# A change to a kernel

A Trainium2 kernel in Tile for eight cores. Each change is traced through the code before it is run; then its result is given, and at the end why.

## The inputs

From the reference program:

~~~python
kernel_name = 'mk_adj_resnorm_d4_adj_r2_82d9f9'
~~~

The reference program's inputs, by name, type and shape, before any split over the cores:

~~~text
x: bfloat16 [4096, 64]
adj: bfloat16 [4096, 4096]
L0_gnn_weight: bfloat16 [64, 64]
L0_gnn_bias: bfloat16 [64]
L1_gnn_W1: bfloat16 [64, 64]
L1_gnn_wih1: bfloat16 [192, 64]
L1_gnn_whh1: bfloat16 [192, 64]
L1_gnn_bih1: bfloat16 [192]
L1_gnn_bhh1: bfloat16 [192]
L1_gnn_W2: bfloat16 [64, 64]
L1_gnn_wih2: bfloat16 [192, 64]
L1_gnn_whh2: bfloat16 [192, 64]
L1_gnn_bih2: bfloat16 [192]
L1_gnn_bhh2: bfloat16 [192]
L2_gnn_W: bfloat16 [64, 64]
L3_gnn_W: bfloat16 [64, 128]
~~~

## The kernel

This version passes the check below.

~~~python
import ml_dtypes
import numpy as np
import concourse.bass as bass
import concourse.tile as tile
from concourse import mybir
DT = mybir.dt
ALU = mybir.AluOpType
AF = mybir.ActivationFunctionType
AX = mybir.AxisListType
ET = mybir.EngineType
NB = 8
CUT = 100.0
EPS = 1e-5
def input_shard_spec():
    return {"adj": (("core_a", "core_b", "hbm"), None)}
def kernel(tc, ins, outs):
    nc = tc.nc
    bf, f32, i16 = DT.bfloat16, DT.float32, DT.int16
    x, adj = ins["x"], ins["adj"]
    out = outs[0]
    pe = nc.tensor
    eye = np.eye(128, dtype=np.float32)
    tri = np.zeros((128, 128), dtype=np.float32)
    for p in range(128):
        tri[p, :p] = -128.0
    own = 128.0 * CUT * eye
    cen = np.kron(np.eye(2), np.eye(64) - 1.0 / 64.0).astype(np.float32)
    sel = np.zeros((128, 640), dtype=np.float32)
    for row, slot in ((0, 0), (1, 1), (2, 3), (3, 0), (4, 1), (5, 4)):
        sel[row, 128 * slot : 128 * slot + 128] = 1.0
    consts_np = np.concatenate(
        [tri + own, -128.0 - tri - own, eye, cen, sel], axis=1
    ).astype(ml_dtypes.bfloat16)
    consts_d = nc.inline_tensor(consts_np, name="consts_np")
    with (
        tc.sbuf_pool(name="big", bufs=1) as big,
        tc.sbuf_pool(name="l0", bufs=6) as l0,
        tc.sbuf_pool(name="l0m", bufs=8) as l0m,
        tc.sbuf_pool(name="lw", bufs=2) as lw,
        tc.psum_pool(name="ps", bufs=1) as psp,
    ):
        banks = [psp.tile([128, 512], f32, name=f"bank{i}") for i in range(8)]
        consts = big.tile([128, 1152], bf, name="consts")
        triw = consts[:, 0:128]
        lowu = consts[:, 128:256]
        ident = consts[:, 256:384]
        cenw = consts[:, 384:512]
        selw = consts[:, 512:1152]
        onesw = big.tile([128, 128], bf, name="onesw")
        nc.vector.memset(onesw[:], -128.0)
        nc.scalar.preload_act_table(AF.Abs_reciprocal_sqrt)
        xall = big.tile([128, NB, 4, 64], bf, name="xall")
        adjT = [big.tile([128, 4, 512], bf, name=f"adjT{a}") for a in range(NB)]
        sync_order = tc.manual_schedule(engines={ET.SP})
        sync_order.__enter__()
        nc.scalar.dma_start(out=consts[:, 0:256], in_=consts_d[:, 0:256])
        def load_adj(a, lo=0, hi=4):
            nc.sync.dma_start_transpose(
                out=adjT[a][:, lo:hi, :], in_=adj[:, 512 * a + 128 * lo : 512 * a + 128 * hi]
            )
        load_adj(7, 2, 4)
        load_adj(7, 0, 2)
        for a in (6, 5, 4, 3):
            load_adj(a)
        def load_x(lo):
            nc.sync.dma_start(
                out=xall[:, lo : lo + 4],
                in_=x[512 * lo : 512 * lo + 2048, :].rearrange("(a t p) f -> p a t f", a=4, p=128),
            )
        xown = big.tile([128, 4, 64], bf, name="xown")
        pid = nc.scalar.partition_id()
        zt = big.tile([128, 512], bf, name="zt")
        nc.vector.memset(zt[:], 0.0)
        ones32 = big.tile([128, 32], bf, name="ones32")
        nc.vector.memset(ones32[:], 1.0)
        epst = big.tile([128, 1], f32, name="epst")
        nc.vector.memset(epst[:], EPS)
        mhalf = big.tile([128, 1], f32, name="mhalf")
        nc.vector.memset(mhalf[:], -0.5)
        gath = [[big.tile([128, NB, 64], bf, name=f"gath{k}{t}")[:] for t in range(4)] for k in range(4)]
        gout = big.tile([128, NB, 256], bf, name="gout")
        def bd_load(name, n, src):
            t = big.tile([128, n, 128], bf, name=name)
            nc.gpsimd.memset(t[:], 0.0)
            for h in range(2):
                s = slice(64 * h, 64 * h + 64)
                nc.sync.dma_start(out=t[s, :, s], in_=src)
            return t
        load_x(4)
        load_adj(2)
        load_adj(1)
        load_x(0)
        load_adj(0)
        nc.sync.dma_start(out=consts[:, 256:1152], in_=consts_d[:, 256:1152])
        one = lambda w: w[:, :].unsqueeze(1)
        gru_in = []
        w0 = bd_load("w0", 1, one(ins["L0_gnn_weight"]))
        b0 = big.tile([128, 1], f32, name="b0")
        b0r = big.tile([128, 1], bf, name="b0r")
        nc.sync.dma_start(
            out=b0r[:], in_=ins["L0_gnn_bias"][:].rearrange("(o f) -> o f", o=1).to_broadcast([2, 64])
        )
        for k in (1, 2):
            wd = bd_load(f"W{k}", 1, one(ins[f"L1_gnn_W{k}"]))
            wih = bd_load(f"wih{k}", 3, ins[f"L1_gnn_wih{k}"][:, :].rearrange("(g o) f -> o g f", g=3))
            whh = bd_load(f"whh{k}", 3, ins[f"L1_gnn_whh{k}"][:, :].rearrange("(g o) f -> o g f", g=3))
            bt = big.tile([128, 2, 64], bf, name=f"bt{k}")
            nc.gpsimd.memset(bt[:], 0.0)
            for i, nm in ((0, "bih"), (3, "bhh")):
                nc.sync.dma_start(
                    out=bt[i : i + 3, :, :],
                    in_=ins[f"L1_gnn_{nm}{k}"][:].rearrange("(g f) -> g f", g=3).unsqueeze(1).to_broadcast([3, 2, 64]),
                )
            gru_in.append((wd, wih, whh, bt))
        pick_s = big.tile([128, 132], f32, name="pick_s")
        nc.gpsimd.tensor_copy(pick_s[:, 0:4], ident[:, 0::32])
        nc.gpsimd.tensor_copy(pick_s[:, 4:], ident)
        w2 = bd_load("w2", 1, one(ins["L2_gnn_W"]))
        w3 = bd_load("w3", 2, ins["L3_gnn_W"][:, :].rearrange("o (s f) -> o s f", s=2))
        sync_order.__exit__(None, None, None)
        def bview(i, n):
            return banks[i][:].bitcast(bf)[:, 0:n]
        def mm(o, lhsT, rhs, start, stop):
            pe.matmul(o, lhsT=lhsT, rhs=rhs, start=start, stop=stop, skip_group_check=True)
        def mm2(o, lhsT, rhs, start, stop):
            for h in range(2):
                half_cols = slice(64 * h, 64 * h + 64)
                mm(o[half_cols, :], lhsT[:, half_cols], rhs, start, stop)
        def tile_of(name, n):
            return big.tile([128, n], bf, name=name)
        w0T, w0c, w2T, w2c, w3c = (tile_of(n, w) for n, w in (("w0T", 128), ("w0c", 128), ("w2T", 128), ("w2c", 128), ("w3c", 256)))
        def tposes(ps, srcs):
            for g, src in enumerate(srcs):
                pe.transpose(ps[:, 128 * g : 128 * g + 128], src, ident)
        gru = []
        for k in range(2):
            gru.append({n: tile_of(f"{n}{k}", w) for n, w in (("wihT", 384), ("wh", 384), ("WT", 128), ("wi", 384))})
            gru[k]["bt"] = gru_in[k][3]
        def g3(t):
            return [t[:, g, :] for g in range(3)]
        vl, M, S2, A1, W = {}, {}, {}, {}, {}
        agg0 = banks[5][:, 0:256]
        CH = (0, 1, 2, 3)
        def mask(k, p=None):
            a = NB - 1 - k
            if k not in M:
                M[k] = l0m.tile([128, 4, 512], bf, name="m")
                S2[k] = l0.tile([128, 2, 512], bf, name="s2")
                W[k] = l0.tile([128, 4, 512], i16, name="w")
            sl = slice(0, 4) if p is None else slice(2 * p, 2 * p + 2)
            nc.vector.tensor_scalar(M[k][:, sl, :], adjT[a][:, sl, :], 0.0, None, op0=ALU.not_equal)
        def sums(k, p=None):
            m = M[k]
            if p is None and k > 3:
                nc.vector.tensor_tensor(S2[k][:], m[:, 0::2, :], m[:, 1::2, :], op=ALU.add)
            else:
                for q in (1, 0):
                    if p is None or p == q:
                        nc.vector.tensor_tensor(S2[k][:, q, :], m[:, 2 * q, :], m[:, 2 * q + 1, :], op=ALU.add)
            if p != 0:
                A1[k] = S2[k][:, 1, :]
                if k:
                    t = l0.tile([128, 512], bf, name="a1")
                    nc.vector.tensor_tensor(t[:], vl[k][:], S2[k][:, 1, :], op=ALU.add)
                    A1[k] = t[:]
            if p != 1 and k < NB - 1:
                vl[k + 1] = l0.tile([128, 512], bf, name="vl")
                nc.vector.tensor_tensor(vl[k + 1][:], A1[k], S2[k][:, 0, :], op=ALU.add)
        def relu(k, t, ch):
            nc.scalar.activation(W[k][:, t, :], ch, AF.Relu)
        def first(k, p):
            ch, t = banks[CH[(2 * k + 1 - p) % 4]][:], 2 * p + 1
            v = (vl[k][:] if k else None) if p else A1[k]
            if v is not None:
                mm2(ch, onesw[:], v, True, False)
            mm2(ch, triw, M[k][:, t, :], v is None, True)
            relu(k, t, ch)
        def second(k, p):
            ch, t = banks[CH[(2 * k + 1 - p) % 4]][:], 2 * p
            mm2(ch, lowu, M[k][:, t + 1, :], False, False)
            mm2(ch, triw, M[k][:, t, :], False, True)
            relu(k, t, ch)
        def agg(k, ts=(3, 2, 1, 0)):
            a = NB - 1 - k
            for t in ts:
                for h in range(2):
                    mm(
                        agg0[64 * h : 64 * h + 64, :].rearrange("q (c n) -> q c n", c=2), xall[:, a, t, :],
                        W[k][:, t, :].bitcast(bf).rearrange("p (c h n) -> p h c n", c=2, h=2)[:, h],
                        k == 0 and t == 3, k == NB - 1 and t == 0,
                    )
        xoT = big.tile([128, 256], bf, name="xoT")
        def own_feat():
            nc.vector.tensor_copy(b0[:], b0r[:])
            xown2 = xown[:].rearrange("p (c h) f -> p c (h f)", c=2)
            for c in range(2):
                mm2(banks[6][:, 128 * c : 128 * c + 128], xown2[:, c, :], ident, True, True)
            mm2(banks[4][:, 0:128], w0[:, 0, :], ident, True, True)
            nc.vector.tensor_scalar(xoT[:], banks[6][:, 0:256], b0[:], None, op0=ALU.add)
            nc.vector.tensor_copy(w0T[:], banks[4][:, 0:128])
        DPS, SCR = 7, 5
        left = [(a, t) for a in reversed(range(NB)) for t in reversed(range(4))]
        def fill(n):
            for _ in range(min(n, len(left))):
                a, t = left.pop(0)
                for g in range(4):
                    pe.matmul(
                        banks[DPS][32 * g : 32 * g + 32, 0:128], lhsT=ones32[:],
                        rhs=adjT[a][:, t, 128 * g : 128 * g + 128], start=(a, t) == (NB - 1, 3), stop=not left,
                        skip_group_check=True, tile_position=(0, 32 * g),
                    )
        pe_pool = tc.manual_schedule(engines={ET.PE, ET.Pool})
        pe_pool.__enter__()
        with tc.manual_schedule(engines={ET.Activation, ET.DVE}):
            def warm(n):
                for _ in range(n):
                    mm(banks[6][:], zt[:, 0:128], zt[:], True, True)
            warm(6)
            mask(0, 1)
            sums(0, 1)
            mask(0, 0)
            sums(0, 0)
            first(0, 1)
            first(0, 0)
            second(0, 1)
            nc.scalar.dma_start(
                out=xown[:], in_=x[bass.ds(pid * 512, 512), :].rearrange("(t p) f -> p t f", t=4)
            )
            mask(1, 1)
            mask(1, 0)
            sums(1)
            fill(4)
            for k in range(1, NB):
                first(k, 1)
                second(k - 1, 0)
                if k == 1:
                    fill(4)
                if k + 1 < NB:
                    if k < 3:
                        mask(k + 1, 1)
                        mask(k + 1, 0)
                    else:
                        mask(k + 1)
                    sums(k + 1)
                first(k, 0)
                second(k, 1)
                if k == 4:
                    for q in range(3):
                        agg(q)
                elif k > 4:
                    agg(k - 2)
            own_feat()
            second(7, 0)
            agg(6)
            mm2(banks[4][:, 128:256], w0T[:], cenw, True, True)
            nc.scalar.copy(w0c[:], banks[4][:, 128:256])
            agg(7)
        PN, TF, GT, AG = (4, 6), (4, 6), (2, 3), (0, 1)
        cs = [slice(0, 128), slice(128, 256)]
        late_order = tc.manual_schedule(engines={ET.Activation, ET.DVE})
        late_order.__enter__()
        with tc.collective(
            replica_groups=[list(range(8))],
            shared_outs=[g for gg in gath for g in gg] + [gout[:]],
            sems=19,
        ) as cc:
            def idle(n):
                for _ in range(n):
                    mm2(banks[SCR][:], zt[:, 0:128], zt[:], True, True)
            def pn(c, h):
                return banks[PN[h]][:, 64 * c : 64 * c + 64]
            def pn_mm(c, lhsT, w, start, stop):
                for h in range(2):
                    mm2(pn(c, h), lhsT, w[:, 64 * h : 64 * h + 64], start, stop)
            def tf(c, i=0):
                return banks[TF[c]][:, 256 + 128 * i : 384 + 128 * i]
            def gt(c, i):
                return banks[GT[c]][:, 128 * i : 128 * i + 128]
            def ag(c):
                return banks[AG[c]][:, 0:128]
            def node(name):
                return big.tile([128, 2, 128], bf, name=name)
            def feat(name):
                return big.tile([128, 256], bf, name=name)
            def tmp(name, c, dt=bf):
                return lw.tile([128, 128], dt, name=f"{name}{c}")
            def half(o, h):
                return o[:, 64 * h : 64 * h + 64]
            def square(c, h, st):
                sq = lw.tile([128, 64], bf, name=f"sq{c}{h}")
                nc.scalar.activation(sq[:], pn(c, h), AF.Square, scale=0.125, accum_out=st[:, h : h + 1])
            def rsqrt(rs, st):
                nc.scalar.activation(rs, st, AF.Abs_reciprocal_sqrt, bias=epst[:])
            def send(k, t, payload):
                cc.remote_dma_broadcast_einops(
                    gath[k][t], payload, remote_sem=cc.sems[4 * k + t], repeat="R p f -> S p R f"
                )
            def norm_send(k, c, o):
                st, var, six, rs = (
                    lw.tile([128, n], f32, name=f"{nm}{c}") for nm, n in (("st", 1), ("var", 2), ("six", 6), ("rs", 2))
                )
                nc.vector.bn_stats(six[:], pn(c, 1))
                nc.vector.bn_aggr(var[:], six[:])
                square(c, 0, st)
                rsqrt(rs[:, 0:1], st[:])
                nc.vector.tensor_scalar(half(o, 0), pn(c, 0), rs[:, 0:1], None, op0=ALU.mult)
                send(k, 2 * c, half(o, 0))
                rsqrt(rs[:, 1:2], var[:, 1:2])
                nc.scalar.activation(half(o, 1), pn(c, 1), AF.Identity, scale=rs[:, 1:2])
                send(k, 2 * c + 1, half(o, 1))
            def recv(k, ts=range(4)):
                for t in ts:
                    cc.wait_inc(cc.sems[4 * k + t], 16, acquire=[gath[k][t]])
            def spmm(k, t, c, start=False, stop=False):
                for a in range(NB):
                    for h in range(2):
                        lo = 256 * c + (h if k == 3 else 128 * h)
                        nodes = slice(lo, 256 * c + 256, 2) if k == 3 else slice(lo, lo + 128)
                        mm(
                            ag(c)[64 * h : 64 * h + 64, :], gath[k][t][:, a, :], adjT[a][:, t, nodes],
                            start and a == 0, stop and a == NB - 1,
                        )
            def to_feat(c, pairs):
                for i, (src, dst) in enumerate(pairs):
                    mm2(tf(c, i), src[:, c, :], ident, True, True)
                    (nc.vector.tensor_copy if c else nc.scalar.copy)(dst[:, cs[c]], tf(c, i))
            scale0 = float(2.0 ** (127 - CUT))
            agg0s = [tmp("agg0s", c) for c in range(2)]
            nc.vector.tensor_scalar_mul(agg0s[0][:], agg0[:, cs[0]], scale0)
            nc.scalar.mul(agg0s[1][:], agg0[:, cs[1]], scale0)
            x1, x1T = node("x1"), feat("x1T")
            pn_mm(0, xoT[:, cs[0]], cenw, True, False)
            pn_mm(1, xoT[:, cs[1]], cenw, False, False)
            fill(5)
            for c in range(2):
                pn_mm(c, agg0s[c][:], w0c[:], False, True)
            for c in range(2):
                norm_send(0, c, x1[:, c, :])
            recv(0)
            nc.scalar.preload_act_table(AF.Sigmoid)
            def prep(k):
                wd, wih, whh, _ = gru_in[k]
                tposes(bview(SCR, 896), g3(whh) + [wd[:, 0, :]] + g3(wih))
            def prep_copies(k):
                g = gru[k]
                nc.vector.tensor_copy(g["WT"][:], bview(SCR, 512)[:, 384:512])
                nc.vector.tensor_copy(g["wihT"][:], bview(SCR, 896)[:, 512:896])
                nc.vector.tensor_copy(g["wh"][:], bview(SCR, 384))
            def prep_wi(k):
                mm2(banks[SCR][:, 0:384], gru[k]["WT"][:], gru[k]["wihT"][:], True, True)
                nc.scalar.copy(gru[k]["wi"][:], banks[SCR][:, 0:384])
            prep(0)
            prep_copies(0)
            def gn(c, i):
                return banks[AG[c]][:, 128 + 128 * i : 256 + 128 * i]
            def biases(k, c):
                bias = gru[k]["bt"][:].rearrange("o h f -> o (h f)")
                mm2(banks[GT[c]][:, 0:256], bias, selw[:, 0:256], True, False)
                mm2(banks[AG[c]][:, 0:384], bias, selw[:, 256:640], True, False)
            def gru_pre(k, c, hT):
                g = gru[k]
                for o, j in ((gt(c, 0), 0), (gt(c, 1), 1), (gn(c, 1), 2)):
                    mm2(o, g["wh"][:, 128 * j : 128 * j + 128], hT[:, cs[c]], False, j == 2)
            def gate_mm(k, c, j, ags):
                o = (gt(c, 0), gt(c, 1), gn(c, 0))[j]
                mm2(o, gru[k]["wi"][:, 128 * j : 128 * j + 128], ags[:], False, True)
            def gru_layer(k, hT, work):
                ags, r, z, omz, t1, t2, zx, n, t3 = (
                    [tmp(nm, c, dt) for c in range(2)]
                    for nm, dt in (
                        ("ags", bf), ("r", f32), ("z", bf), ("omz", bf), ("t1", f32), ("t2", f32), ("zx", bf),
                        ("n", bf), ("t3", bf),
                    )
                )
                def gates(c, between=None):
                    gate_mm(k, c, 0, ags[c])
                    if between:
                        between()
                    gate_mm(k, c, 1, ags[c])
                    gate_mm(k, c, 2, ags[c])
                    nc.scalar.activation(r[c][:], gt(c, 0), AF.Sigmoid)
                    nc.scalar.activation(z[c][:], gt(c, 1), AF.Sigmoid)
                    nc.scalar.activation(omz[c][:], gt(c, 1), AF.Sigmoid, scale=-1.0)
                def mul1(c):
                    nc.vector.tensor_tensor(t1[c][:], r[c][:], gn(c, 1), op=ALU.mult)
                def add2(c):
                    nc.vector.tensor_tensor(t2[c][:], t1[c][:], gn(c, 0), op=ALU.add)
                    nc.scalar.activation(n[c][:], t2[c][:], AF.Tanh)
                def mulz(c):
                    (nc.vector if c else nc.gpsimd).tensor_tensor(zx[c][:], z[c][:], hT[:, cs[c]], op=ALU.mult)
                def mul3(c):
                    nc.vector.tensor_tensor(t3[c][:], omz[c][:], n[c][:], op=ALU.mult)
                if k == 0:
                    spmm(k, 0, 0)
                spmm(k, 1, 0)
                work(0)
                spmm(k, 0, 1)
                work(1)
                gru_pre(k, 0, hT)
                spmm(k, 2, 0)
                gru_pre(k, 1, hT)
                work("b")
                spmm(k, 3, 0, stop=True)
                nc.vector.tensor_copy(ags[0][:], ag(0))
                spmm(k, 1, 1)
                gates(0)
                mulz(0)
                spmm(k, 2, 1)
                spmm(k, 3, 1, stop=True)
                mul1(0)
                add2(0)
                nc.vector.tensor_copy(ags[1][:], ag(1))
                work("c")
                mul3(0)
                if k == 0:
                    pn_mm(0, zx[0][:], ident, True, False)
                    gates(1, lambda: pn_mm(0, t3[0][:], ident, False, True))
                else:
                    gates(1)
                work("d")
                yield t3[0], zx[0], lambda: mul1(1), lambda: add2(1)
                mulz(1)
                work("e")
                mul3(1)
                if k == 0:
                    pn_mm(1, zx[1][:], ident, True, False)
                    pn_mm(1, t3[1][:], ident, False, True)
                yield t3[1], zx[1], None, None
            def work_a(i):
                if i in (0, 1):
                    to_feat(i, [(x1, x1T)])
                elif i == "b":
                    prep_wi(0)
                elif i == "c":
                    prep(1)
                elif i == "e":
                    fill(len(left))
                    for c in range(2):
                        biases(1, c)
                    recv(1, (0,))
                    spmm(1, 0, 0)
            for c in range(2):
                biases(0, c)
            fill(11)
            h1, h1T = node("h1"), feat("h1T")
            for c, (_, _, more1, more2) in enumerate(gru_layer(0, x1T, work_a)):
                for h in range(2):
                    nc.vector.tensor_scalar(half(h1[:, c, :], h), pn(c, h), 0.0, None, op0=ALU.max)
                    send(1, 2 * c + h, half(h1[:, c, :], h))
                if c == 0:
                    more1()
                    more2()
            recv(1, (1, 2, 3))
            prep_copies(1)
            degs = big.tile([128, 128], f32, name="degs")
            deg, dcl, dsq, dnode, rdn = (
                big.tile([128, 4], f32, name=n) for n in ("deg", "dcl", "dsq", "dnode", "rdn")
            )
            dnb, rdb = (big.tile([128, 4, 64], f32, name=n) for n in ("dnb", "rdb"))
            rdeg, dinv = (big.tile([128, 256], f32, name=n) for n in ("rdeg", "dinv"))
            nc.vector.tensor_copy(degs[:], banks[DPS][:, 0:128])
            def spread(bank, col, b):
                for c in range(2):
                    o = banks[bank][:, col + 128 * c : col + 128 * c + 128]
                    mm(o, b[:, 2 * c : 2 * c + 2, :].rearrange("p t f -> p (t f)"), pick_s[:, 4:], True, True)
            def work_b(i):
                if i in (0, 1):
                    to_feat(i, [(h1, h1T)])
                elif i == "b":
                    prep_wi(1)
                elif i == "c":
                    mm(banks[DPS][:, 0:4], degs[:], pick_s[:, 0:4], True, True)
                elif i == "e":
                    nc.vector.tensor_copy(rdb[:], rdn[:].unsqueeze(2).to_broadcast([128, 4, 64]))
                    for c in range(2):
                        for g in range(2):
                            for h in range(2):
                                lo = 256 + 128 * c + 64 * g
                                mm(
                                    banks[SCR][64 * h : 64 * h + 64, lo : lo + 64], rdb[:, 2 * c + g, :],
                                    pick_s[:, 4 + h :: 2], True, True,
                                )
                elif i == "d":
                    for c in range(2):
                        pn_mm(c, x1T[:, cs[c]], cenw, c == 0, False)
                    pe.transpose(bview(SCR, 128), w2[:, 0, :], ident)
            def idle2(n):
                for _ in range(n):
                    mm2(banks[GT[0]][:], zt[:, 0:128], zt[:], True, True)
            x2, y2 = node("x2"), node("y2")
            def tf2(c, j, n=1):
                return banks[GT[c]][:, 256 + 128 * j : 256 + 128 * (j + n)]
            def turn2(c, j):
                mm2(tf2(c, j), (y2, x2)[j][:, c, :], ident, True, True)
            def scale2(c, rs):
                for h in range(2):
                    t = 2 * c + h
                    nc.vector.scalar_tensor_tensor(
                        half(y2[:, c, :], h), pn(c, h), rs[:, h : h + 1],
                        dnode[:, t : t + 1].to_broadcast([128, 64]), op0=ALU.mult, op1=ALU.mult,
                    )
                    send(2, t, half(y2[:, c, :], h))
            def own2(c, rs):
                for h in range(2):
                    nc.vector.tensor_scalar(half(x2[:, c, :], h), pn(c, h), rs[:, h : h + 1], None, op0=ALU.mult)
            for c, (t3, zx, more1, more2) in enumerate(gru_layer(1, h1T, work_b)):
                hp, hr = tmp("hp", c), tmp("hr", c)
                if c:
                    nc.scalar.copy(dnb[:], dnode[:].unsqueeze(2).to_broadcast([128, 4, 64]))
                    nc.scalar.preload_act_table(AF.Abs_reciprocal_sqrt)
                    spread(DPS, 128, dnb)
                else:
                    nc.vector.tensor_scalar(dcl[:], banks[DPS][:, 0:4], 1.0, 1e-35, op0=ALU.add, op1=ALU.max)
                    nc.gpsimd.tensor_tensor(dsq[:], dcl[:], mhalf[:].to_broadcast([128, 4]), op=ALU.pow)
                nc.vector.tensor_tensor(hp[:], t3[:], zx[:], op=ALU.add)
                if c:
                    scale2(0, rs)
                else:
                    nc.vector.tensor_scalar(deg[:], banks[DPS][:, 0:4], 1.0, None, op0=ALU.add)
                nc.vector.tensor_scalar(hr[:], hp[:], 0.0, None, op0=ALU.max)
                pn_mm(c, hr[:], cenw, False, True)
                if c:
                    mm2(banks[SCR][:, 64:192], w2T[:], cenw, True, True)
                    turn2(0, 0)
                else:
                    nc.scalar.copy(w2T[:], bview(SCR, 128))
                    idle2(2)
                    for i in range(2):
                        mm2(banks[GT[1]][:, 128 * i : 128 * i + 128], w3[:, i, :], cenw, True, True)
                    idle2(1)
                    more1()
                    six, var = lw.tile([128, 2, 6], f32, name="six"), lw.tile([128, 2, 2], f32, name="var")
                    rs = lw.tile([128, 2], f32, name="rsp")
                    for h in range(2):
                        nc.vector.bn_stats(six[:, h, :], pn(0, h))
                    for h in range(2):
                        nc.vector.bn_aggr(var[:, h, :], six[:, h, :])
                    ve = lw.tile([128, 2], f32, name="ve")
                    nc.gpsimd.tensor_scalar(ve[:], var[:, :, 1], EPS, None, op0=ALU.add)
                    nc.gpsimd.tensor_tensor(rs[:], ve[:], mhalf[:].to_broadcast([128, 2]), op=ALU.pow)
                    more2()
                    nc.vector.scalar_tensor_tensor(dnode[:], deg[:], 0.0, dsq[:], op0=ALU.is_gt, op1=ALU.mult)
                    nc.vector.reciprocal(rdn[:], deg[:])
            rs0 = rs
            st, var, six, rs = (
                lw.tile([128, n], f32, name=nm) for nm, n in (("st2", 1), ("var2", 2), ("six2", 6), ("rs2", 2))
            )
            nc.vector.bn_stats(six[:], pn(1, 1))
            nc.vector.bn_aggr(var[:], six[:])
            square(1, 0, st)
            rsqrt(rs[:, 0:1], st[:])
            rsqrt(rs[:, 1:2], var[:, 1:2])
            scale2(1, rs)
            own2(0, rs0)
            own2(1, rs)
            nc.vector.tensor_copy(dinv[:], banks[DPS][:, 128:384])
            nc.scalar.copy(w2c[:], banks[SCR][:, 64:192])
            xyT = [big.tile([128, 2, 128], bf, name=f"xyT{c}") for c in range(2)]
            nc.scalar.copy(xyT[0][:, 0, :], tf2(0, 0))
            recv(2)
            def tail(k, scale, hook, post, late=lambda c: None):
                a = [tmp("ags", c) for c in range(2)]
                spmm(k, 0, 0, True)
                spmm(k, 1, 0)
                hook(0)
                spmm(k, 0, 1, True)
                hook(1)
                spmm(k, 2, 0)
                hook(2)
                spmm(k, 3, 0, stop=True)
                nc.vector.tensor_tensor(a[0][:], ag(0), scale[:, cs[0]], op=ALU.mult)
                spmm(k, 1, 1)
                hook(3)
                post(0, a[0])
                spmm(k, 2, 1)
                spmm(k, 3, 1, stop=True)
                nc.vector.tensor_tensor(a[1][:], ag(1), scale[:, cs[1]], op=ALU.mult)
                late(0)
                idle(1)
                post(1, a[1])
                late(1)
            def own_mm(c):
                mm2(ag(c), ident, xyT[c][:, 0, :], False, False)
                pn_mm(c, xyT[c][:, 1, :], cenw, c == 0, False)
            def pre2(i):
                if i == 1:
                    turn2(0, 1)
                    nc.scalar.copy(xyT[0][:, 1, :], tf2(0, 1))
                elif i == 2:
                    turn2(1, 0)
                    turn2(1, 1)
                    nc.vector.tensor_copy(xyT[1][:].rearrange("p i n -> p (i n)"), tf2(1, 0, 2))
                    nc.scalar.copy(rdeg[:], banks[SCR][:, 256:512])
                    own_mm(0)
                elif i == 3:
                    own_mm(1)
            x3, x3T = node("x3"), feat("x3T")
            def post2(c, a):
                pn_mm(c, a[:], w2c[:], False, True)
                norm_send(3, c, x3[:, c, :])
            tail(2, dinv, pre2, post2)
            recv(3)
            idle(2)
            def rows4(c, feats, w, start, stop):
                for i in range(2):
                    mm(banks[PN[i]][64 * c : 64 * c + 64, 0:128], feats[:, i::2], w, start, stop)
            def pre3(i):
                if i < 2:
                    for g in range(2):
                        for h in range(2):
                            mm(
                                tf(i)[64 * h : 64 * h + 64, 64 * g : 64 * g + 64], half(x3[:, i, :], g),
                                ident[:, h::2], True, True,
                            )
                    (nc.vector.tensor_copy if i else nc.scalar.copy)(x3T[:, cs[i]], tf(i))
                elif i == 2:
                    for c in range(2):
                        rows4(c, x3T[:, cs[c]], w3c[:, 0:128], True, False)
            x4 = big.tile([128, 256], bf, name="x4")
            st4 = big.tile([128, 4, 2], f32, name="st4")
            six4 = big.tile([128, 2, 6], f32, name="six4")
            rs4 = big.tile([128, 4], f32, name="rs4")
            sq4 = big.tile([128, 64], bf, name="sq4")
            def post3(c, a):
                rows4(c, a[:], w3c[:, 128:256], False, True)
                q = slice(64 * c, 64 * c + 64)
                lo, hi = (banks[PN[i]][q, 0:128] for i in range(2))
                for h in range(2):
                    nc.scalar.activation(
                        sq4[q, :], half(lo, h), AF.Square, scale=0.125, accum_out=st4[q, h, 1:2]
                    )
                    nc.vector.bn_stats(six4[q, h, :], half(hi, h))
                for h in range(2):
                    nc.vector.bn_aggr(st4[q, 2 + h, :], six4[q, h, :])
                nc.scalar.activation(rs4[q, :], st4[q, :, 1], AF.Abs_reciprocal_sqrt, bias=epst[q, :])
                for h in range(2):
                    nc.scalar.activation(half(x4[q, 0:128], h), half(lo, h), AF.Identity, scale=rs4[q, h : h + 1])
            def send3(c):
                q = slice(64 * c, 64 * c + 64)
                nc.vector.tensor_tensor(
                    x4[q, 128:256].rearrange("p (h f) -> p h f", h=2),
                    banks[PN[1]][q, 0:128].rearrange("p (h f) -> p h f", h=2),
                    rs4[q, 2:4].unsqueeze(2).to_broadcast([64, 2, 64]), op=ALU.mult,
                )
                for t in range(1 + c):
                    b = out_part(c, t)
                    cc.remote_dma_broadcast_einops(
                        gout[b, :, :], x4[b, :], remote_sem=cc.sems[16 + c + t], repeat="R p f -> S p R f"
                    )
            def out_part(c, t):
                return slice(64 + 32 * t, 96 + 32 * t) if c else slice(0, 64)
            nc.vector.tensor_tensor(w3c[:, 0:128], banks[GT[1]][:, 0:128], cenw, op=ALU.add)
            nc.vector.tensor_copy(w3c[:, 128:256], banks[GT[1]][:, 128:256])
            tail(3, rdeg, pre3, post3, send3)
            outv = out[:, :].rearrange("(a p t) f -> p a (t f)", a=NB, p=128)
            for c, t in ((0, 0), (1, 0), (1, 1)):
                b = out_part(c, t)
                cc.wait_inc(cc.sems[16 + c + t], 16, acquire=[gout[b, :, :]])
                (nc.sync if c else nc.scalar).dma_start(out=outv[b], in_=gout[b, :, :])
        late_order.__exit__(None, None, None)
        pe_pool.__exit__(None, None, None)
~~~

## The check

Each version is built for the chip and then run in the instruction-level simulator with its race detector on. The run must end, and the outputs must be finite and agree with the reference within bounds. A version can fail by a data race, a semaphore race, a deadlock, NaN or inf, wrong values, a read of memory that it has not written, or a refusal by the build. The simulator fills memory that was never written with NaN and refuses most reads of bytes that still belong to an earlier tile. Tile gives a tile its slot at its first write; tiles of one tag take their slots in the order in which the code first writes them, while other ready work may be reordered; a deadlock over slots is found when the kernel is built.

## Change 1, to the kernel above

~~~diff
--- before.py
+++ after.py
@@ -576,7 +576,7 @@
                 spmm(k, 3, 1, stop=True)
                 nc.vector.tensor_tensor(a[1][:], ag(1), scale[:, cs[1]], op=ALU.mult)
                 late(0)
-                idle(1)
+                mm2(banks[AG[0]][:], zt[:, 0:128], zt[:], True, True)
                 post(1, a[1])
                 late(1)
             def own_mm(c):
@@ -601,9 +601,13 @@
             tail(2, dinv, pre2, post2)
             recv(3)
             idle(2)
+            def rows(c, u):
+                bank = ((4, 2, 6, 6), (5, 3, 7, 7))[c][u]
+                lo = 64 if u == 3 else 0
+                return banks[bank][64 * c : 64 * c + 64, lo : lo + 64]
             def rows4(c, feats, w, start, stop):
-                for i in range(2):
-                    mm(banks[PN[i]][64 * c : 64 * c + 64, 0:128], feats[:, i::2], w, start, stop)
+                for u in range(4):
+                    mm(rows(c, u), feats[:, u // 2 :: 2], half(w, u % 2), start and u != 3, stop)
             def pre3(i):
                 if i < 2:
                     for g in range(2):
@@ -624,24 +628,23 @@
             def post3(c, a):
                 rows4(c, a[:], w3c[:, 128:256], False, True)
                 q = slice(64 * c, 64 * c + 64)
-                lo, hi = (banks[PN[i]][q, 0:128] for i in range(2))
                 for h in range(2):
                     nc.scalar.activation(
-                        sq4[q, :], half(lo, h), AF.Square, scale=0.125, accum_out=st4[q, h, 1:2]
+                        sq4[q, :], rows(c, h), AF.Square, scale=0.125, accum_out=st4[q, h, 1:2]
                     )
-                    nc.vector.bn_stats(six4[q, h, :], half(hi, h))
+                    nc.vector.bn_stats(six4[q, h, :], rows(c, 2 + h))
                 for h in range(2):
                     nc.vector.bn_aggr(st4[q, 2 + h, :], six4[q, h, :])
                 nc.scalar.activation(rs4[q, :], st4[q, :, 1], AF.Abs_reciprocal_sqrt, bias=epst[q, :])
-                for h in range(2):
-                    nc.scalar.activation(half(x4[q, 0:128], h), half(lo, h), AF.Identity, scale=rs4[q, h : h + 1])
+                nc.scalar.activation(x4[q, 0:64], rows(c, 0), AF.Identity, scale=rs4[q, 0:1])
             def send3(c):
                 q = slice(64 * c, 64 * c + 64)
                 nc.vector.tensor_tensor(
                     x4[q, 128:256].rearrange("p (h f) -> p h f", h=2),
-                    banks[PN[1]][q, 0:128].rearrange("p (h f) -> p h f", h=2),
+                    banks[(6, 7)[c]][q, 0:128].rearrange("p (h f) -> p h f", h=2),
                     rs4[q, 2:4].unsqueeze(2).to_broadcast([64, 2, 64]), op=ALU.mult,
                 )
+                nc.vector.tensor_scalar(x4[q, 64:128], rows(c, 1), rs4[q, 1:2], None, op0=ALU.mult)
                 for t in range(1 + c):
                     b = out_part(c, t)
                     cc.remote_dma_broadcast_einops(
~~~

### Trace

1. Hunks, in order.
 - `tail`: `idle(1)` (writes bank 5, `SCR`) becomes an `mm2` of zeros over all 512 columns of `banks[AG[0]]`, bank 0.
 - New `rows(c, u)`: banks 4, 2, 6, 6 for c=0 at partitions 0-63; banks 5, 3, 7, 7 for c=1 at partitions 64-127. Columns are 0:64, or 64:128 for u=3.
 - `rows4`: four 64-column matmuls instead of two of 128 columns; the start flag is off for u=3.
 - `post3`: squares, `bn_stats` and one Identity activation now read `rows`; the second Identity is gone.
 - `send3`: the wide multiply reads bank 6 or 7, and a new vector `tensor_scalar` writes `x4[q, 64:128]`.
 - No semaphore, pool tag or tile is added.

2. Does the zero `mm2` destroy a live sum in bank 0? In `tail`, `a[0]` reads `ag(0)` right after `spmm(k, 3, 0, stop=True)`. The new write comes after `spmm(k, 3, 1)` and `late(0)`. Nothing after it in the same tail reads `ag(0)`: `post(1, a[1])` uses the tile made from bank 1. The vector read of bank 0 and the PE write are accesses to one PSUM tile, which Tile orders. In tail 2 the accumulated `own_mm(0)` share of bank 0 is already inside `a[0]`.

3. What does tail 3 find in bank 0 after tail 2? Bits set and zeros in all columns. `spmm(3, 0, 0, True)` passes start at a=0 for h=0 (partitions 0-63) and for h=1 (partitions 64-127). Each start clears its own two quadrants, and every later matmul of the group passes False. Output width there is `slice(lo, 256, 2)`: lo=0 gives 128 nodes and lo=1 gives 128 nodes (1..255). The sums start fresh.

4. Operands of the zero `mm2`: `zt[:, 0:128]` is split into 64 stationary columns per half, moving `zt[:]` has 512 columns, and the output half is 64 × 512 fp32, exactly one 2 KiB bank. `zt` was memset at the beginning. Legal.

5. Index map of `rows4`. Before, bank `PN[i]` held `feats[:, i::2]` against 128 weight columns. Now u=0: i=0, half 0; u=1: i=0, half 1; u=2: i=1, half 0; u=3: i=1, half 1. `feats` is 128 wide, so a step of 2 gives 64 stationary columns and 64 output rows, matching `64 * c : 64 * c + 64`. `half(w, 1)` of `w3c[:, 128:256]` is 64 columns. The old `half(lo, h)` is `rows(c, h)`, and the old `half(hi, h)` is `rows(c, 2 + h)`. Every consumer uses that map.

6. Accumulation bits, c=0, first call (start=True). u=0 starts bank 4, quadrants 0-1; u=1 starts bank 2; u=2 starts bank 6 and clears the whole bank over those quadrants, then sets columns 0:64. u=3 has False and lands on columns 64:128 of bank 6, whose bits were just cleared, so it overwrites. The PSUM page of the Trainium skill describes exactly this idiom: start only on the first matmul in a bank and quadrant, with disjoint columns. If u=3 had also started, bits of u=2 would be lost; `start and u != 3` closes that. c=1: banks 5, 3, 7 in quadrants 2-3, the same. c=0 and c=1 never share a bank.

7. Second call, `post3`, has start False everywhere. Does anything clear those bits between? After `hook(2)` PE issues `spmm(3, 3, 0)` (bank 0), `spmm(3, 1, 1)` (bank 1), `hook(3)` (no branch of `pre3` applies), then `rows4(0, ...)`, spmm on bank 1, the zero `mm2` on bank 0, and `rows4(1, ...)`. The old `idle(1)` would have started bank 5 before `rows4(1)` and erased the u=0 partial sum; its replacement on bank 0 removes exactly that. `idle(2)` after `recv(3)` still writes bank 5, but precedes `hook(2)` on PE, whose matmuls complete in program order.

8. Old contents of the newly used banks.
 - Bank 2: `tf2(0, 0)` and `tf2(0, 1)` are copied to `xyT[0]` before and in `pre2(1)`. No reader follows.
 - Bank 3: `tf2(1, 0, 2)` is copied in `pre2(2)`. Columns 0:256 hold the w3 product, read by the two `w3c` writes placed before `tail(3, ...)`. The first `rows4(1)` writes bank 3 after those reads in the code, and needs the first half of `w3c` anyway; the second read gets the same-tile ordering.
 - Bank 5: columns 256:512 go to `rdeg` in `pre2(2)`, columns 64:192 to `w2c` earlier. Tail 2's own `idle(1)` no longer touches it.
 - Bank 7: columns 128:384 go to `dinv` before `recv(2)`; columns 0:4 were read by `dcl` and `deg`.
 Nothing live is overwritten.

9. Banks 4 and 6 still hold `tf(i)` at columns 256:384. `pre3(0)` and `pre3(1)` copy them out to `x3T`, and each `rows4(c, ...)` needs only its own half, `x3T[:, cs[c]]`. Starts clear bits rather than bytes, and the copies are traced first. The old PN values of `x3` were read by `norm_send(3, ...)` before `recv(3)`.

10. Could ACT and DVE collide in one bank? In `post3` ACT reads banks 4 and 2 while DVE reads bank 6. In `send3(0)` DVE reads bank 2, which ACT's second Square also read; the pair is on one tile, so Tile serialises it. `rs4`, which the DVE op needs, follows the Squares anyway through `st4`.

11. Is `x4` fully written before sending? ACT writes 0:64, the wide multiply writes 128:256, the new `tensor_scalar` writes 64:128 with `rs4[q, 1:2]`, and the remote send of `x4[b, :]` comes after all three. The scale index matches the former h=1. The wide multiply reads columns 0:128 of bank 6 or 7, that is u=2 and u=3, with `rs4[q, 2:4]`.

12. Is the new DVE operation legal? One PSUM tensor input, a [64, 1] fp32 pointer scalar on the same partitions, bf16 output in SBUF. The wide multiply has one PSUM and one SBUF input. Neither has two SBUF tensor inputs, so the quadrant hang cannot begin there.

13. Could the orders on PE, ACT and DVE form a cycle? `send3(0)` on DVE waits for `rs4` from ACT, which waits for `rows4(0, ...)`, issued on PE before `spmm(3, 2, 1)`. The zero `mm2` waits only for the vector read `a[0]`, earlier in the DVE order. DVE's `a[1]` needs only `spmm` on bank 1. `post3(1)` follows. No edge points backwards.

14. Leftover names: `lo, hi` has no remaining use in `post3`; `rows` is defined before `rows4` and both callers; `idle` still serves `idle(2)`.

15. Weighing: no fault was found. The riskiest new access is the u=0 partial sum of c=1 in bank 5, the warm-up bank; moving the warm matmul to bank 0 closes it, and `start and u != 3` closes the shared banks 6 and 7. The forecast is a pass.

Verdict before the run: it passes the check (chance of passing: 91 in 100).

### Result

The version passed the check.

## Why change 1 passed

A near version was refused by the build:

~~~text
AssertionError: scalar_tensor_tensor: in0 and in1 cannot both be in PSUM; an instruction reads at most one non-scalar input from PSUM (copy one to SBUF first)
~~~

From that version to this one:

~~~diff
--- before.py
+++ after.py
@@ -577,5 +577,5 @@
                 nc.vector.tensor_tensor(a[1][:], ag(1), scale[:, cs[1]], op=ALU.mult)
                 late(0)
-                idle(1)
+                mm2(banks[AG[0]][:], zt[:, 0:128], zt[:], True, True)
                 post(1, a[1])
                 late(1)
@@ -602,9 +602,11 @@
             recv(3)
             idle(2)
-            def rows(c, i):
-                return banks[(PN, GT)[c][i]][64 * c : 64 * c + 64, 0:128]
+            def rows(c, u):
+                bank = ((4, 2, 6, 6), (5, 3, 7, 7))[c][u]
+                lo = 64 if u == 3 else 0
+                return banks[bank][64 * c : 64 * c + 64, lo : lo + 64]
             def rows4(c, feats, w, start, stop):
-                for i in range(2):
-                    mm(rows(c, i), feats[:, i::2], w, start, stop)
+                for u in range(4):
+                    mm(rows(c, u), feats[:, u // 2 :: 2], half(w, u % 2), start and u != 3, stop)
             def pre3(i):
                 if i < 2:
@@ -621,5 +623,5 @@
             x4 = big.tile([128, 256], bf, name="x4")
             st4 = big.tile([128, 4, 2], f32, name="st4")
-            sv4 = big.tile([128, 64], bf, name="sv4")
+            six4 = big.tile([128, 2, 6], f32, name="six4")
             rs4 = big.tile([128, 4], f32, name="rs4")
             sq4 = big.tile([128, 64], bf, name="sq4")
@@ -627,23 +629,21 @@
                 rows4(c, a[:], w3c[:, 128:256], False, True)
                 q = slice(64 * c, 64 * c + 64)
-                lo, hi = rows(c, 0), rows(c, 1)
                 for h in range(2):
                     nc.scalar.activation(
-                        sq4[q, :], half(lo, h), AF.Square, scale=0.125, accum_out=st4[q, h, 1:2]
+                        sq4[q, :], rows(c, h), AF.Square, scale=0.125, accum_out=st4[q, h, 1:2]
                     )
-                    nc.vector.scalar_tensor_tensor(
-                        sv4[q, :], half(hi, h), 1.0 / 64.0, half(hi, h), op0=ALU.mult, op1=ALU.mult,
-                        accum_out=st4[q, 2 + h, 1:2],
-                    )
+                    nc.vector.bn_stats(six4[q, h, :], rows(c, 2 + h))
+                for h in range(2):
+                    nc.vector.bn_aggr(st4[q, 2 + h, :], six4[q, h, :])
                 nc.scalar.activation(rs4[q, :], st4[q, :, 1], AF.Abs_reciprocal_sqrt, bias=epst[q, :])
-                for h in range(2):
-                    nc.scalar.activation(half(x4[q, 0:128], h), half(lo, h), AF.Identity, scale=rs4[q, h : h + 1])
+                nc.scalar.activation(x4[q, 0:64], rows(c, 0), AF.Identity, scale=rs4[q, 0:1])
             def send3(c):
                 q = slice(64 * c, 64 * c + 64)
                 nc.vector.tensor_tensor(
                     x4[q, 128:256].rearrange("p (h f) -> p h f", h=2),
-                    rows(c, 1).rearrange("p (h f) -> p h f", h=2),
+                    banks[(6, 7)[c]][q, 0:128].rearrange("p (h f) -> p h f", h=2),
                     rs4[q, 2:4].unsqueeze(2).to_broadcast([64, 2, 64]), op=ALU.mult,
                 )
+                nc.vector.tensor_scalar(x4[q, 64:128], rows(c, 1), rs4[q, 1:2], None, op0=ALU.mult)
                 for t in range(1 + c):
                     b = out_part(c, t)
~~~

The rule that decides the case is that one Vector instruction may read at most one non-scalar input from PSUM. It comes from the build's message. The Trainium skill's PSUM page agrees and adds that the chip would read the second input as zeros with no error (not run here).

The near version broke it in `post3`: `scalar_tensor_tensor` took `half(hi, h)` as both in0 and in1, and `hi` was `rows(c, 1)`, a PSUM bank. This version replaces it with `nc.vector.bn_stats(six4[q, h, :], rows(c, 2 + h))`, which has a single PSUM input. `bn_aggr` then reads only `six4` in SBUF. The two operations in `send3` each take one PSUM tensor plus `rs4` from SBUF.

The new bank layout could also have broken the sums, though no run shows this. Bank 6 (or 7) holds u=2 and u=3, so a second start would clear the bits of u=2. `start and u != 3` prevents that. The c=1, u=0 sum sits in bank 5, which the old `idle(1)` restarted with zeros before `post(1, a[1])`. The zero `mm2` on `banks[AG[0]]` removes that, because `a[0]` has already been read from bank 0.

The trace in hindsight. The forecast was right. Steps 6, 7 and 12 decided it: the start flags in the shared banks, the warm-up write moved off bank 5, and one PSUM input per Vector operation. Step 12 covered only the two `send3` operations; `bn_stats`, which replaced the refused instruction of the near version, also has one PSUM input. Recounts hold: 64-column pieces, 128 strided nodes, 512 fp32 = 2 KiB, and banks 4, 2, 6 apart from 5, 3, 7. The pass settles, for the simulator only, the ordering doubts of steps 8 to 10 and the absence of a cycle in step 13.

To carry over. When statistics or scaling are taken straight from PSUM, count the non-scalar PSUM inputs of each Vector instruction, including one view passed twice. When accumulators move to other banks, check every start matmul that hits those banks between the group's first and last call.
